# A change to a kernel

A Trainium2 kernel in raw Bass. Each change is traced through the code before it is run; then its result is given, and at the end why.

## The inputs

The reference program's inputs, by name, type and shape:

~~~text
x: float32 [4096, 128]
adj: int32 [4096, 4096]
L0_gnn_w_qkv: float32 [128, 384]
L0_gnn_w_proj: float32 [128, 128]
L0_gnn_b_proj: float32 [128]
L0_gnn_w1: float32 [128, 512]
L0_gnn_b1: float32 [512]
L0_gnn_w2: float32 [512, 128]
L0_gnn_b2: float32 [128]
L0_gnn_g1: float32 [128]
L0_gnn_be1: float32 [128]
L0_gnn_g2: float32 [128]
L0_gnn_be2: float32 [128]
L1_gnn_Wt: float32 [64, 128]
L1_gnn_bt: float32 [64]
L1_gnn_Wa: float32 [1, 64]
L1_gnn_ba: float32 [1]
L1_gnn_Wp: float32 [128, 64]
L1_gnn_bp: float32 [128]
L1_gnn_gamma: float32 [128]
L1_gnn_beta: float32 [128]
~~~

## The kernel

This version passes the check below. Parts that the changes do not touch are left out, as marked.

~~~python
from contextlib import ExitStack
import concourse.bass as bass
from concourse import mybir
F32 = mybir.dt.float32
BF16 = mybir.dt.bfloat16
I32 = mybir.dt.int32
ALU = mybir.AluOpType
ACT = mybir.ActivationFunctionType
AX = mybir.AxisListType
ds = bass.ds
P = 128
D = 128
H, HD = 8, 16
HG = H // 2
CH = 512
# ... lines 16 to 19 left out
HID = 64
# ... lines 21 to 31 left out
def gnn_kernel(nc, x, adj, adj_t, wq_rows, wk_rows, wv, w_proj, b_proj, w1, b1, w2, b2, g1, be1, g2, be2,
               Wt, wt_t, bt, Wa, ba, wp2, bp, gamma, beta, out):
    N = x.shape[0]
    NT, NC = N // P, N // CH
    TLS = 2 * NC * NT
    TILES = NC * NT
    GROUPS = TILES // MGROUP
    SCALE = float(HD) ** -0.5
    m_dram = nc.dram_tensor("mask_t", (NC, P, NT, CH), BF16).ap()
# ... lines 41 to 44 left out
    with ExitStack() as ctx:
        def sb(name, shape, dt):
            return ctx.enter_context(nc.sbuf_tensor(name, shape, dt))
        def sem(name):
            return ctx.enter_context(nc.semaphore(name))
        kq = sb("kq", [P, 10 * N], BF16)
        probs = sb("probs", [P, SLOTS, 2, 2 * CH], F32)
        v_sb = sb("v_sb", [P, NT, H * VW], F32)
# ... lines 53 to 70 left out
        ps = ctx.enter_context(nc.psum_tensor("ps", [P, 8, CH], F32))
        k_pack = kq[:, 0:4 * N].rearrange("p (g i n) -> p g i n", g=2, i=2)
        q_pack = kq[:, 4 * N:10 * N].rearrange("p (g i n) -> p g i n", g=2, i=3)
        edges = kq[:, :].rearrange("p (s t q) -> p s t q", s=5, t=NT // 2)
# ... lines 75 to 116 left out
        bn_made = sem("bn_made")
        var_made = sem("var_made")
        eps_added = sem("eps_added")
        rstd_made, offset_made = sem("rstd_made"), sem("offset_made")
        xn_made = sem("xn_made")
        xT_done = sem("xT_done")
        hT_made = sem("hT_made")
        k_done, q_done, v_done = sem("k_done"), sem("q_done"), sem("v_done")
        k_hi_made, q_hi_made = sem("k_hi_made"), sem("q_hi_made")
        k_rest_made, q_rest_made = sem("k_rest_made"), sem("q_rest_made")
        k_mid_made, q_mid_made = sem("k_mid_made"), sem("q_mid_made")
        k_lo_made, q_lo_made = sem("k_lo_made"), [sem("q_lo_made0"), sem("q_lo_made1")]
        v_made = sem("v_made")
        summed, sq_made = sem("summed"), sem("sq_made")
        heads_made = sem("heads_made")
        norms_done = sem("norms_done")
        bound_step = sem("bound_step")
        bound_turned = sem("bound_turned")
        flag_made = sem("flag_made")
        adj_loaded = [sem(f"adj_loaded{u}") for u in range(2)]
        mask_stored = [sem(f"mask_stored{u}") for u in range(2)]
        mask_made = sem("mask_made")
        cleared = sem("cleared")
        scored = sem("scored")
        premasked = sem("premasked")
        opened = sem("opened")
        exped = sem("exped")
        postmasked = sem("postmasked")
        pv_done = sem("pv_done")
        acc_copied = [sem("acc_copied0"), sem("acc_copied1")]
        acc_stored = sem("acc_stored")
        sums_in, inverted, inverse_stored = sem("sums_in"), sem("inverted"), sem("inverse_stored")
        v_words = v_sb[:, :, :].rearrange("p t k -> p (t k)")
        adj_words = adj_in[:, :, :, :].rearrange("p a t q -> p (a t q)").bitcast(F32)
        eb = taker(adj_words, q_words)
        m_words = m01[:, :, :].rearrange("p s q -> p (s q)").bitcast(F32)
        wb = taker(pool_words, v_words, m_words)
        lb = taker(tail_words)
        w1_sb, w2_sb, wp_sb, wp2_sb = lb(FF), lb(FF // P, D), lb(D), lb(D)
        wt_aug, wt_raw, wa_c = lb(HID + 2), lb(D), lb(1)
        bproj_r, b2_r, bp_r, gamma_r, beta_r = lb(D), lb(D), lb(D), lb(D), lb(D)
        bt_r, wa_r, ba_r = lb(HID + 1), lb(HID), lb(1)
        b1_c, g2_c, be2_c = lb(FF // P), lb(1), lb(1)
        x2_sb = wb(NT, D)
        h3 = wb(NT * 96).bitcast(BF16).rearrange("p (t k) -> p t k", k=3 * HID)
        outs, xr, xb = [eb(2, CH), eb(2, CH)], [eb(SUB, D), eb(SUB, D)], [eb(SUB, D), eb(SUB, D)]
        attT, x1 = [eb(CH), eb(CH)], [eb(SUB, D), eb(SUB, D)]
        x1b, h2, h2T = [eb(SUB, D), eb(SUB, D)], wb(SUB, D), wb(CH)
        ff, hsum, onesf = wb(FF // P, CH), eb(SUB, HID), eb(P)
        bn2, mv2, rstd2 = eb(SUB, 6), eb(SUB, 2), eb(SUB)
        x2, x2T = wb(SUB, D), wb(CH)
        hid, rest_h = wb(SUB, HID + 1), wb(SUB, HID)
        s_row, e1, e0, mx = wb(NT), wb(NT), wb(NT), wb(NT)
        b_sb, s_sb = wb(CH), wb(CH)
        x2c, y, y_out = wb(SUB, D), wb(SUB, D), [wb(SUB, D), wb(SUB, D)]
        csT, csum_w = wb(P), wb(D)
        ybn, ymv, yrs = wb(SUB, 6), wb(SUB, 2), wb(SUB)
        den, aw, ew = wb(SUB), wb(SUB), wb(SUB)
        counts_sb = [wb(MGROUP * CH // 2).bitcast(BF16).rearrange("p (t q) -> p t q", q=CH) for _ in range(2)]
        BANK_A, BANK_B = (0, 3), (1, 4)
        NM = FF // P
        HALF = NT // 2
        ERING = 5
        B_FF, B_OUT, B_ACC, B_TURN, B_HID, B_PROJ = 0, 2, 3, 5, 6, 7
        counted, counts_stored = sem("counted"), sem("counts_stored")
        counts_in = [sem("counts_in0"), sem("counts_in1")]
        tail_in = sem("tail_in")
        acc_in = [sem("acc_in0"), sem("acc_in1")]
        wa_made, wa_copied, bt_step = sem("wa_made"), sem("wa_copied"), sem("bt_step")
        attT_made = sem("attT_made")
        projected = sem("projected")
        xb_made = sem("xb_made")
        x1_made, bn2_made, mv2_made = sem("x1_made"), sem("bn2_made"), sem("mv2_made")
        eps2_added, rstd2_made, x1b_made = sem("eps2_added"), sem("rstd2_made"), sem("x1b_made")
        warmed = sem("warmed")
        h2_made, h2_turned, h2T_made = sem("h2_made"), sem("h2_turned"), sem("h2T_made")
        ff1_done, gelu_made, ff2_done = sem("ff1_done"), sem("gelu_made"), sem("ff2_done")
        x2_made, x2b_made, x2_turned, x2T_made = sem("x2_made"), sem("x2b_made"), sem("x2_turned"), sem("x2T_made")
        hid_done, hid_made, hsum_made = sem("hid_done"), sem("hid_made"), sem("hsum_made")
        h_hi_made, h_rest_made, h_mid_made, h_lo_made = (sem("h_hi_made"), sem("h_rest_made"), sem("h_mid_made"),
# ... lines 197 to 203 stand in the diff
        folded, low_summed, deg_done = sem("folded"), sem("low_summed"), sem("deg_done")
        y_done = sem("y_done")
        den_step, x2c_made, y_step, scaled = sem("den_step"), sem("x2c_made"), sem("y_step"), sem("scaled")
        yr_added, yr_made = sem("yr_added"), sem("yr_made")
        out_made, out_stored = sem("out_made"), [sem("out_stored0"), sem("out_stored1")]
        turns = [0, 2, 1] + list(range(3, 2 * NC))
        def per_row(v, n=D):
            return v.rearrange("p (a d) -> p a d", a=1).to_broadcast([P, SUB, n])
        def by_tile(b, n=D):
            return ps[:, b, 0:SUB * n].rearrange("p (s d) -> p s d", s=SUB)
        def y_bank(s):
            b, at = (B_OUT, s * D) if s < 2 else (B_HID, P + (s - 2) * D)
            return ps[:, b, at:at + D]
        def proj_bank(c):
            return B_PROJ if c > 0 else B_FF + 1
        LOADED = 16 * 4
        def load_sums(sp, c):
            if c >= 2:
                sp.wait_ge(attT_made, c - 1)
                sp.wait_ge(xb_made, c - 1)
            for g in range(2):
                rows_of = a_dram[c, :, g, :].rearrange("(h r) n -> h r n", r=RT)
                sp.dma_start(outs[c % 2][g * HG * HD:(g + 1) * HG * HD, 0, :], rows_of[:, 0:HD, :])\
                    .then_inc(acc_in[c % 2], 16)
            sp.dma_start(outs[c % 2][:, 1, :], inv_dram[c].rearrange("h (a n) -> h a n", a=1).to_broadcast([H, HD, CH]))\
                .then_inc(acc_in[c % 2], 16)
            sp.dma_start(xr[c % 2][:, :, :], x[c * CH:(c + 1) * CH, :].rearrange("(s p) d -> p s d", p=P))\
                .then_inc(acc_in[c % 2], 16)
        def load_head_sums(sp, c):
            sp.wait_ge(acc_stored, 32 * (c + 1))
            if c > 0:
                sp.wait_ge(inverse_stored, 16 * c)
            for g in range(2):
                rows_of = a_dram[c % NC, :, g, :].rearrange("(h r) (s n) -> h r s n", r=RT, s=HD)
                for hh in range(HG):
                    at = (g * HG + hh) * HD
                    sp.dma_start(head_sums[at:at + HD, :], rows_of[hh, HD, :, :]).then_inc(sums_in, 16)
        def store_inverse(sp, c):
            sp.wait_ge(inverted, c + 1)
            sp.dma_start(inv_dram[c % NC].rearrange("h (s n) -> (h s) n", s=HD), head_sums[:, :])\
                .then_inc(inverse_stored, 16)
        def invert(dve, c):
            dve.wait_ge(sums_in, 16 * H * (c + 1))
            nc.vector.reciprocal(head_sums[:, :], head_sums[:, :]).then_inc(inverted, 1)
        def load_edges(sp, i):
            if i >= ERING:
                sp.wait_ge(edges_used, i - ERING + 1)
            j, half = turns[i] // 2, turns[i] % 2
            sp.dma_start(edges[:, i % ERING, :, :], m_dram[j, :, half * HALF:(half + 1) * HALF, :])\
                .then_inc(edges_in[i % ERING], 16)
        def load_counts(sp, j):
            if j >= 2:
                sp.wait_ge(deg_done, j - 1)
            sp.dma_start(counts_sb[j % 2], d_dram[j, :, :, :]).then_inc(counts_in[j % 2], 16)
        def tail_parameters(sp):
            for dst, src in ((w1_sb, w1), (w2_sb[:, :, :], w2.rearrange("(m p) d -> p m d", p=P)),
                             (wp_sb, w_proj), (wp2_sb, wp2), (wt_aug[:, 0:HID], wt_t), (wt_raw[0:HID, :], Wt),
                             (wa_c[0:HID, :], Wa.rearrange("a b -> b a"))):
                sp.dma_start(dst, src).then_inc(tail_in, 16)
            for r, v in ((bproj_r, b_proj), (b2_r, b2), (bp_r, bp), (gamma_r, gamma), (beta_r, beta),
                         (bt_r[:, 0:HID], bt), (wa_r, Wa.rearrange("a b -> (a b)")), (ba_r, ba)):
                sp.dma_start(r, v.rearrange("(a n) -> a n", a=1).to_broadcast([P, v.shape[0]])).then_inc(tail_in, 16)
            for m in range(NM):
                sp.dma_start(b1_c[:, m:m + 1], b1[m * P:(m + 1) * P].rearrange("(p a) -> p a", a=1))\
                    .then_inc(tail_in, 16)
            for dst, src in ((g2_c, g2), (be2_c, be2)):
                sp.dma_start(dst, src.rearrange("(p a) -> p a", a=1)).then_inc(tail_in, 16)
        N_TAIL_IN = 16 * (17 + NM)
        def tail_sync(sp, R, store_counts):
            for u in range(2):
                sp.wait_ge(mask_stored[u], 16 * (GROUPS // 2) * R)
                sp.wait_ge(adj_loaded[u], 16 * (GROUPS // 2) * R)
            sp.wait_ge(inverse_stored, 16 * (NC * R - 1))
            load_sums(sp, 0)
            load_sums(sp, 1)
            store_counts(NC * R - 1)
            for g in range(2):
                sp.wait_ge(acc_copied[g], NC * R)
                sp.dma_start(a_dram[NC - 1, :, g, :], acc_sb[:, g, :]).then_inc(acc_stored, 16)
            load_sums(sp, 2)
            load_head_sums(sp, NC * R - 1)
            sp.wait_ge(scored, TLS * R)
            load_edges(sp, 0)
            load_sums(sp, 3)
            load_edges(sp, 1)
            load_sums(sp, 4)
            store_inverse(sp, NC * R - 1)
            load_sums(sp, 5)
            load_edges(sp, 2)
            load_sums(sp, 6)
            load_edges(sp, 3)
            sp.wait_ge(inverse_stored, 16 * NC * R)
            load_sums(sp, NC - 1)
            load_edges(sp, 4)
            sp.wait_ge(counts_stored, 16 * NC * R)
            load_counts(sp, 0)
            load_counts(sp, 1)
            for n in range(ERING, 2 * NC):
# ... lines 302 to 306 left out
        def tail_gpsimd(pool, R):
            pool.wait_ge(tail_in, N_TAIL_IN)
            pool.wait_ge(scored, TLS * R)
            def input_bias(c):
# ... lines 311 to 313 left out
                nc.gpsimd.tensor_tensor(xb[c % 2], xr[c % 2], per_row(bproj_r), ALU.add).then_inc(xb_made, 1)
# ... lines 315 to 318 left out
            def x1_bias(c):
# ... lines 320 to 324 left out
                nc.gpsimd.tensor_tensor(x1b[c % 2], x1[c % 2], per_row(b2_r), ALU.add).then_inc(x1b_made, 1)
            def x2_bias(c):
                pool.wait_ge(x2_made, c + 1)
                nc.gpsimd.tensor_tensor(x2_sb[:, c * SUB:(c + 1) * SUB, :], x2, per_row(bp_r), ALU.add)\
                    .then_inc(x2b_made, 1)
            def hidden_sum(c):
# ... lines 331 to 335 left out
                nc.gpsimd.tensor_tensor(hsum, hsum, hid[:, :, 0:HID], ALU.add).then_inc(hsum_made, 1)
            def fold_counts(j):
                c = counts_sb[j % 2]
                pool.wait_ge(counts_in[j % 2], 16 * (j // 2 + 1))
                nc.gpsimd.tensor_tensor(c[:, 0:2, :], c[:, 0:2, :], c[:, 2:4, :], ALU.add).then_inc(folded, 1)
                pool.wait_ge(folded, 2 * j + 1)
                nc.gpsimd.tensor_tensor(c[:, 0, :], c[:, 0, :], c[:, 1, :], ALU.add).then_inc(folded, 1)
# ... lines 343 to 361 left out
            for n in range(NC + 1):
                at = slice(0, SUB) if n < NC - 1 else slice(2 * (n - NC + 1), 2 * (n - NC + 1) + 2)
# ... lines 364 to 368 left out
        def tail_scalar(act, R):
# ... lines 370 to 388 left out
            def hidden_high(c):
                act.wait_ge(hid_made, c + 1)
                nc.scalar.activation(h3[:, c * SUB:(c + 1) * SUB, 0:HID], hid[:, :, 0:HID], ACT.Copy)\
                    .then_inc(h_hi_made, 1)
            def hidden_middle(c):
                act.wait_ge(h_rest_made, c + 1)
                nc.scalar.activation(h3[:, c * SUB:(c + 1) * SUB, HID:2 * HID], rest_h, ACT.Copy)\
                    .then_inc(h_mid_made, 1)
            act.wait_ge(wa_made, 1)
            nc.scalar.activation(wt_aug[:, HID:HID + 1], ps[:, B_HID, 0:1], ACT.Copy).then_inc(wa_copied, 1)
# ... lines 399 to 419 left out
            def low_sums(j):
                act.wait_ge(low_summed, j + 1)
                if j > 0:
                    act.wait_ge(s_made, 2 * j)
                nc.scalar.activation(b_sb, ps[:, BANK_B[j % 2], :], ACT.Copy).then_inc(b_copied, 1)
# ... lines 425 to 430 left out
            for j in range(NC):
                low_sums(j)
                if j == 0:
                    act.wait_ge(cs_done, 1)
                    nc.scalar.activation(csT[0:HID, :], ps[0:HID, B_OUT, 0:P], ACT.Copy).then_inc(cs_copied, 1)
# ... lines 436 to 440 left out
        def tail_vector(dve, R, copy_acc):
            dve.wait_ge(tail_in, N_TAIL_IN)
            nc.vector.tensor_tensor(small[:, 0:4, :].rearrange("p a b -> p (a b)"), bt_r[:, 0:HID], wa_r, ALU.mult)\
                .then_inc(bt_step, 1)
            dve.wait_ge(bt_step, 1)
            nc.vector.tensor_reduce(bt_r[:, HID:HID + 1], small[:, 0:4, :], AX.XY, ALU.add).then_inc(bt_step, 1)
            dve.wait_ge(bt_step, 2)
            nc.vector.tensor_tensor(bt_r[:, HID:HID + 1], bt_r[:, HID:HID + 1], ba_r, ALU.add).then_inc(bt_step, 1)
# ... lines 449 to 454 left out
            def first_sum(c):
# ... lines 456 to 459 left out
                    dve.wait_ge(h2_made, c - 1)
                nc.vector.tensor_tensor(x1[c % 2], by_tile(proj_bank(c)), xb[c % 2], ALU.add).then_inc(x1_made, 1)
                dve.wait_ge(x1_made, c + 1)
                for s in range(SUB):
                    last = nc.vector.bn_stats(bn2[:, s, :], x1[c % 2][:, s, :])
                last.then_inc(bn2_made, 1)
                dve.wait_ge(bn2_made, c + 1)
                for s in range(SUB):
                    last = nc.vector.bn_aggr(mv2[:, s, :], bn2[:, s, :])
                last.then_inc(mv2_made, 1)
                dve.wait_ge(mv2_made, c + 1)
                if c >= 1:
                    dve.wait_ge(h2_made, c)
                nc.vector.tensor_scalar(rstd2, mv2[:, :, 1], EPS, None, ALU.add).then_inc(eps2_added, 1)
            def normalise_x1(c):
                dve.wait_ge(rstd2_made, c + 1)
                if c >= 1:
                    dve.wait_ge(h2_turned, c)
                for s in range(SUB):
                    last = nc.vector.tensor_scalar(h2[:, s, :], x1[c % 2][:, s, :], mv2[:, s, 0:1],
                                                   rstd2[:, s:s + 1], ALU.subtract, ALU.mult)
                last.then_inc(h2_made, 1)
            def second_sum(c):
                dve.wait_ge(ff2_done, c + 1)
                dve.wait_ge(x1b_made, c + 1)
                if c >= 1:
                    dve.wait_ge(x2_turned, c)
                    dve.wait_ge(x2b_made, c)
                nc.vector.tensor_tensor(x2, by_tile(B_OUT), x1b[c % 2], ALU.add).then_inc(x2_made, 1)
            def hidden(c):
                dve.wait_ge(hid_done, c + 1)
                dve.wait_ge(bt_step, 3)
                if c >= 1:
                    dve.wait_ge(hsum_made, c)
                    dve.wait_ge(h_lo_made, c)
                nc.vector.tensor_tensor(hid, by_tile(B_HID, HID + 1), per_row(bt_r, HID + 1), ALU.add)\
                    .then_inc(hid_made, 1)
            def hidden_parts(c):
                at = slice(c * SUB, (c + 1) * SUB)
                dve.wait_ge(hid_made, c + 1)
                nc.vector.scalar_tensor_tensor(out=s_row[:, at], in0=hid[:, :, HID], scalar=0.2,
                                               in1=hid[:, :, HID], op0=ALU.mult, op1=ALU.max)
                dve.wait_ge(h_hi_made, c + 1)
                nc.vector.tensor_tensor(rest_h, hid[:, :, 0:HID], h3[:, at, 0:HID], ALU.subtract)\
                    .then_inc(h_rest_made, 1)
            def hidden_low(c):
                at = slice(c * SUB, (c + 1) * SUB)
                dve.wait_ge(h_mid_made, c + 1)
                nc.vector.tensor_tensor(h3[:, at, 2 * HID:3 * HID], rest_h, h3[:, at, HID:2 * HID],
                                        ALU.subtract).then_inc(h_lo_made, 1)
            normalise_att(0)
            for g in range(2):
                copy_acc(NC * R - 1, g)
            first_sum(0)
            normalise_x1(0)
            normalise_att(1)
            for i in range(NC):
                if i + 1 < NC:
                    first_sum(i + 1)
                if i >= 2:
                    hidden_low(i - 2)
                if i + 1 < NC:
                    normalise_x1(i + 1)
                if i + 2 < NC:
                    normalise_att(i + 2)
                if i == 2:
                    invert(dve, NC * R - 1)
                second_sum(i)
                if i >= 1:
                    hidden(i - 1)
                    hidden_parts(i - 1)
            hidden_low(NC - 2)
            hidden(NC - 1)
            hidden_parts(NC - 1)
            hidden_low(NC - 1)
            dve.wait_ge(h_lo_made, NC)
            nc.vector.tensor_scalar(mx, s_row, NEG, None, ALU.max).then_inc(row_step, 1)
            dve.wait_ge(row_step, 1)
            nc.vector.tensor_tensor(e1, s_row, mx, ALU.subtract)
            nc.vector.tensor_scalar(e0, mx, -1.0, NEG, ALU.mult, ALU.add).then_inc(row_step, 1)
# ... lines 540 to 550 stand in the diff
                        .then_inc(s_made, 1)
            def weights(j):
                at = slice(j * SUB, (j + 1) * SUB)
                dve.wait_ge(deg_done, j + 1)
                if j > 0:
                    dve.wait_ge(y_step, 6 * j)
                nc.vector.tensor_tensor(den, ps[:, B_TURN, 0:SUB], e1[:, at], ALU.mult).then_inc(den_step, 1)
                dve.wait_ge(den_step, 4 * j + 1)
                nc.vector.scalar_tensor_tensor(out=den, in0=e0[:, at], scalar=float(N), in1=den,
                                               op0=ALU.mult, op1=ALU.add).then_inc(den_step, 1)
                dve.wait_ge(den_step, 4 * j + 2)
                nc.vector.reciprocal(den, den).then_inc(den_step, 1)
                dve.wait_ge(den_step, 4 * j + 3)
                nc.vector.tensor_tensor(ew, e0[:, at], den, ALU.mult)
                nc.vector.tensor_tensor(aw, e1[:, at], den, ALU.mult).then_inc(den_step, 1)
                dve.wait_ge(den_step, 4 * j + 4)
                if j == 0:
                    dve.wait_ge(csw_made, 1)
                for s in range(SUB):
                    last = nc.vector.scalar_tensor_tensor(out=x2c[:, s, :], in0=csum_w, scalar=ew[:, s:s + 1],
                                                          in1=x2_sb[:, j * SUB + s, :], op0=ALU.mult, op1=ALU.add)
                last.then_inc(x2c_made, 1)
            def residual(j, u):
                dve.wait_ge(x2c_made, j + 1)
                dve.wait_ge(y_done, 2 * j + u + 1)
                if j > 0:
                    dve.wait_ge(out_made, 2 * j - 1 + u)
                for s in range(2 * u, 2 * u + 2):
                    last = nc.vector.scalar_tensor_tensor(out=y[:, s, :], in0=y_bank(s),
                                                          scalar=aw[:, s:s + 1], in1=x2c[:, s, :],
                                                          op0=ALU.mult, op1=ALU.add)
                last.then_inc(y_step, 1)
                dve.wait_ge(y_step, 6 * j + 3 * u + 1)
                for s in range(2 * u, 2 * u + 2):
                    last = nc.vector.bn_stats(ybn[:, s, :], y[:, s, :])
                last.then_inc(y_step, 1)
                dve.wait_ge(y_step, 6 * j + 3 * u + 2)
                for s in range(2 * u, 2 * u + 2):
                    last = nc.vector.bn_aggr(ymv[:, s, :], ybn[:, s, :])
                last.then_inc(y_step, 1)
            def add_eps(j, at):
                dve.wait_ge(y_step, 6 * j + 3 * (at.stop // 2))
                if j > 0:
                    dve.wait_ge(out_made, 2 * j)
                nc.vector.tensor_scalar(yrs[:, at], ymv[:, at, 1], EPS, None, ALU.add).then_inc(yr_added, 1)
            def finish(j, at, n):
                for s in range(at.start, at.stop):
                    last = nc.vector.scalar_tensor_tensor(out=y[:, s, :], in0=y[:, s, :], scalar=ymv[:, s, 0:1],
                                                          in1=gamma_r, op0=ALU.subtract, op1=ALU.mult)
                last.then_inc(scaled, 1)
                dve.wait_ge(scaled, n + 1)
                dve.wait_ge(yr_made, n + 1)
                if j > 1:
                    dve.wait_ge(out_stored[j % 2], 32 * (j // 2))
                for s in range(at.start, at.stop):
                    last = nc.vector.scalar_tensor_tensor(out=y_out[j % 2][:, s, :], in0=y[:, s, :], scalar=yrs[:, s:s + 1],
                                                          in1=beta_r, op0=ALU.mult, op1=ALU.add)
                    if s % 2 == 1:
# ... lines 609 to 625 stand in the diff
            def project(c):
                pe.wait_ge(attT_made, c + 1)
                if c >= 1:
                    pe.wait_ge(x1_made, c)
                else:
                    pe.wait_ge(opened, TLS * R)
                    pe.wait_ge(premasked, 2 * TLS * R)
                if c == 1:
                    pe.wait_ge(acc_copied[1], NC * R)
                for s in range(SUB):
                    last = nc.tensor.matmul(ps[:, proj_bank(c), s * D:(s + 1) * D], attT[c % 2][:, s * P:(s + 1) * P],
                                            wp_sb, start=True, stop=True)
                last.then_inc(projected, 1)
            def turn_h2(c):
                pe.wait_ge(h2_made, c + 1)
                if c >= 1:
                    pe.wait_ge(h2T_made, c)
                for s in range(SUB):
                    last = nc.tensor.transpose(ps[:, B_TURN, s * P:(s + 1) * P], h2[:, s, :], identf[:, :])
                last.then_inc(h2_turned, 1)
            def turn_x2(c):
                pe.wait_ge(x2_made, c + 1)
                if c >= 1:
                    pe.wait_ge(hid_made, c)
                else:
                    pe.wait_ge(wa_copied, 1)
                for s in range(SUB):
                    last = nc.tensor.transpose(ps[:, B_HID, s * P:(s + 1) * P], x2[:, s, :], identf[:, :])
                last.then_inc(x2_turned, 1)
            def ff1(c, ms):
                pe.wait_ge(h2T_made, c + 1)
                for m in ms:
                    if NM * c + m >= 2:
                        pe.wait_ge(gelu_made, NM * c + m - 1)
                    nc.tensor.matmul(ps[:, B_FF + m % 2, :], w1_sb[:, m * P:(m + 1) * P], h2T,
                                     start=True, stop=True).then_inc(ff1_done, 1)
            def ff2(c):
                pe.wait_ge(gelu_made, NM * c + NM)
                if c >= 1:
                    pe.wait_ge(x2_made, c)
                for s in range(SUB):
                    for m in range(NM):
                        last = nc.tensor.matmul(ps[:, B_OUT, s * D:(s + 1) * D],
                                                ff[:, m, s * P:(s + 1) * P], w2_sb[:, m, :],
                                                start=m == 0, stop=m == NM - 1)
                last.then_inc(ff2_done, 1)
            def hidden(c):
                pe.wait_ge(x2T_made, c + 1)
                for s in range(SUB):
                    last = nc.tensor.matmul(ps[:, B_HID, s * (HID + 1):(s + 1) * (HID + 1)],
                                            x2T[:, s * P:(s + 1) * P], wt_aug[:, 0:HID + 1], start=True, stop=True)
                last.then_inc(hid_done, 1)
            products(TLS * R - 4)
            products(TLS * R - 3)
            project(0)
            products(TLS * R - 2)
            products(TLS * R - 1)
            pe.wait_ge(acc_copied[0], NC * R)
            nc.tensor.matmul(ps[:, B_HID, 0:1], wt_raw[0:HID, :], wa_c[0:HID, :], start=True, stop=True)\
                .then_inc(wa_made, 1)
            turn_h2(0)
            for i in range(NC):
                if i + 1 < NC:
                    project(i + 1)
                ff1(i, (0, 1, 2, 3))
                if i >= 1:
                    turn_x2(i - 1)
                ff2(i)
                if i + 1 < NC:
                    turn_h2(i + 1)
                if i >= 1:
                    hidden(i - 1)
            def sums_low(i):
                n = turns[i]
                j, half = n // 2, n % 2
                pe.wait_ge(edges_in[i % ERING], 16 * (i // ERING + 1))
                if half == 0 and j >= 2:
                    pe.wait_ge(b_copied, j - 1)
                for t in range(half * HALF, (half + 1) * HALF):
                    r = (t % 2) * HID
                    last = nc.tensor.matmul(ps[r:r + HID, BANK_B[j % 2], :], h3[:, t, 2 * HID:3 * HID],
                                            edges[:, i % ERING, t % HALF, :], start=t < 2, stop=t >= NT - 2)
                if half == 1:
                    last.then_inc(low_summed, 1)
            def sums_high(i):
                n = turns[i]
                j, half = n // 2, n % 2
                if half == 0 and j >= 2:
                    pe.wait_ge(s_made, 2 * j - 2)
                for t in range(half * HALF, (half + 1) * HALF):
# ... lines 716 to 721 stand in the diff
                for s in range(SUB):
                    last = nc.tensor.matmul(ps[0:HID, B_OUT, 0:P], hsum[:, s, :], onesf,
                                            start=s == 0, stop=s == SUB - 1)
                last.then_inc(cs_done, 1)
            def project_columns():
                pe.wait_ge(cs_copied, 1)
                nc.tensor.matmul(ps[:, B_OUT, P:2 * P], csT[0:HID, :], wp2_sb[0:HID, :], start=True, stop=True)\
                    .then_inc(csw_done, 1)
            def degrees(j):
                pe.wait_ge(folded, 2 * j + 2)
                if j > 0:
                    pe.wait_ge(den_step, 4 * j - 3)
                for s in range(SUB):
# ... lines 735 to 742 stand in the diff
                    elif j == 0:
                        pe.wait_ge(csw_made, 1)
                    else:
                        pe.wait_ge(y_step, 6 * j - 5)
                    for s in range(2 * u, 2 * u + 2):
                        last = nc.tensor.matmul(y_bank(s), s_sb[:, s * P:(s + 1) * P], wp2_sb,
                                                start=True, stop=True)
                    last.then_inc(y_done, 1)
            pe.wait_ge(h_lo_made, NC // 2)
            pe.wait_ge(gelu_made, NM * NC)
            pe.wait_ge(x1_made, NC)
            sums_low(0)
            turn_x2(NC - 1)
            sums_high(0)
            hidden(NC - 1)
            sums_low(1)
            sums_high(1)
            pe.wait_ge(h_lo_made, NC)
            sums_low(2)
            column_sums()
            degrees(0)
            sums_high(2)
            project_columns()
            sums_low(3)
# ... lines 767 to 780 stand in the diff
            gm_used[0] += n
            return pool_words[:, gm_used[0] - n:gm_used[0]]
        gm_adj = gm_part(N).bitcast(I32)
        gm_mask = gm_part(N // 2).bitcast(BF16)
        gm_s = gm_part(N)
        gm_q = gm_part(6 * P // 2).bitcast(BF16).rearrange("p (g i q) -> p g i q", g=2, i=3)
        gm_c = gm_part(2 * H).rearrange("p (a h) -> p a h", h=H)
        gm_c3 = gm_part(2 * H).bitcast(BF16)[:, 0:3 * H].rearrange("p (a h) -> p a h", h=H)
        gm_ct = gm_part(P // 2).bitcast(BF16)
        gm_loaded = sem("gm_loaded")
        gm_converted = sem("gm_converted")
        gm_scored = sem("gm_scored")
        gm_masked = sem("gm_masked")
        gm_maxed = sem("gm_maxed")
        gm_split = sem("gm_split")
        gm_turned = sem("gm_turned")
        gm_copied = sem("gm_copied")
        gm_stored = sem("gm_stored")
        gm_zeroed = sem("gm_zeroed")
        gm_phase = sem("gm_phase")
        def maximum_sync(sp):
            sp.sem_inc(gm_stored, 16)
            with sp.Fori(0, NT) as T:
                sp.wait_ge(gm_stored, 16 * T + 16)
                sp.dma_start(gm_adj, adj[ds(T * P, P), :]).then_inc(gm_loaded, 16)
                sp.wait_ge(gm_copied, T + 1)
                settle(sp)
                sp.dma_start(shift_dram[:, ds(T * P, P)], gm_ct[0:3 * H, :]).then_inc(gm_stored, 16)
            sp.wait_ge(gm_stored, 16 * NT + 16)
            sp.wait_ge(gm_zeroed, 1)
            parts = shift_dram.rearrange("(a h) n -> h a n", a=3)
            for h in range(H):
                row = RT * (h % HG)
                sp.dma_start(q_shift[row:row + 3, h // HG, :], parts[h, :, :]).then_inc(gm_stored, 16)
            sp.wait_ge(gm_stored, 16 * NT + 16 + 16 * H)
        def maximum_none(eng):
            eng.sem_inc(settled, 1)
        def maximum_vector(dve):
            nc.vector.memset(q_shift[:, :, :], 0.0).then_inc(gm_zeroed, 1)
            dve.sem_inc(gm_maxed, 1)
            with dve.Fori(0, NT) as T:
                dve.wait_ge(gm_loaded, 16 * T + 16)
                settle(dve)
                nc.vector.tensor_scalar(gm_mask, gm_adj, 0.0, -BIG, ALU.is_equal, ALU.mult)
                nc.vector.tensor_copy(gm_q, q_pack[:, :, :, ds(T * P, P)]).then_inc(gm_converted, 1)
                dve.wait_ge(gm_converted, T + 1)
                settle(dve)
                for h in range(H):
                    dve.wait_ge(gm_scored, T * H + h + 1)
                    dve.wait_ge(gm_maxed, T * H + h + 1)
                    nc.vector.tensor_tensor(gm_s, ps[:, 0:NC, :].rearrange("p b n -> p (b n)"), gm_mask,
                                            ALU.add).then_inc(gm_masked, 1)
                    dve.wait_ge(gm_masked, T * H + h + 1)
                    nc.vector.tensor_reduce(gm_c[:, 0, h:h + 1], gm_s, AX.X, ALU.max, negate=True)\
                        .then_inc(gm_maxed, 1)
                dve.wait_ge(gm_maxed, T * H + H + 1)
                nc.vector.tensor_copy(gm_c3[:, 0, :], gm_c[:, 0, :]).then_inc(gm_split, 1)
                dve.wait_ge(gm_split, 4 * T + 1)
                nc.vector.tensor_tensor(gm_c[:, 1, :], gm_c[:, 0, :], gm_c3[:, 0, :], ALU.subtract)\
                    .then_inc(gm_split, 1)
                dve.wait_ge(gm_split, 4 * T + 2)
                nc.vector.tensor_copy(gm_c3[:, 1, :], gm_c[:, 1, :]).then_inc(gm_split, 1)
                dve.wait_ge(gm_split, 4 * T + 3)
                nc.vector.tensor_tensor(gm_c3[:, 2, :], gm_c[:, 1, :], gm_c3[:, 1, :], ALU.subtract)\
                    .then_inc(gm_split, 1)
                dve.wait_ge(gm_turned, T + 1)
                nc.vector.tensor_copy(gm_ct[0:3 * H, :], bank16[0][0:3 * H, 0:P]).then_inc(gm_copied, 1)
        def maximum_tensor(pe):
            with pe.Fori(0, NT) as T:
                pe.wait_ge(gm_converted, T + 1)
                settle(pe)
                for h in range(H):
                    g, row = h // HG, slice(RT * (h % HG), RT * (h % HG) + RT)
                    pe.wait_ge(gm_maxed, T * H + h + 1)
                    settle(pe)
                    for kb in range(NC):
                        for i in range(3):
                            last = nc.tensor.matmul(ps[:, kb, :], gm_q[row, g, i, :],
                                                    k_pack[row, g, i % 2, kb * CH:(kb + 1) * CH],
                                                    start=i == 0, stop=i == 2)
# ... lines 861 to 867 left out
        def rows(hh):
            return slice(RT * hh, RT * hh + RT)
        BOUND_STEP = 2 * NT + 8 * 4 * NC + 16
# ... lines 871 to 899 left out
        def _(sp):
# ... lines 901 to 905 left out
            def load_adj(G):
                if G >= 2:
                    sp.wait_ge(mask_made, MGROUP * (G - 1))
                c, t = G * MGROUP // NT % NC, G * MGROUP % NT
                sp.dma_start(adj_in[:, G % 2, :, :], adj_t[c, :, t:t + MGROUP, :]).then_inc(adj_loaded[G % 2], 16)
            def store_mask(G):
                sp.wait_ge(mask_made, MGROUP * (G + 1))
                c, t, at = G * MGROUP // NT % NC, G * MGROUP % NT, (G % 2) * MGROUP
                sp.dma_start(m_dram[c, :, t:t + MGROUP, :], m01[:, at:at + MGROUP, :])\
                    .then_inc(mask_stored[G % 2], 16)
            def store_counts(c):
                sp.wait_ge(counted, 16 * (NT // MGROUP) * (c + 1))
# ... lines 918 to 922 left out
            per_chunk = NT // MGROUP
# ... lines 924 to 980 left out
        def _(pool):
# ... lines 982 to 1012 left out
            def query_low(j, g):
                at = slice(j * CH, j * CH + CH)
# ... lines 1015 to 1017 left out
            def square(j, i):
                at = slice(j * CH, j * CH + CH)
# ... lines 1020 to 1029 left out
            def add_square(j, i):
                pool.wait_ge(sq_made, 4 * j + i + 1)
                nc.gpsimd.tensor_tensor(sq_sum[:, i, :], sq_sum[:, i, :], sq, ALU.add).then_inc(summed, 1)
            norm_steps = [(square, 0, i) for i in range(4)]
            norm_steps += [(f, j, i) for j in range(1, NC) for i in range(4) for f in (square, add_square)]
            def count(G):
                first = G % (NT // MGROUP) == 0
# ... lines 1037 to 1039 left out
                if G > 0 and first:
                    pool.wait_ge(counts_stored, 16 * (G // (NT // MGROUP)))
# ... lines 1042 to 1044 left out
                else:
                    copy = pool.dma_start(counts[:, :, :], m01[:, at:at + MGROUP, :], accum_op=ALU.add)
# ... lines 1047 to 1070 left out
            for k in range(TLS):
# ... lines 1072 to 1084 left out
                m = k - 2 * NT - 4
# ... lines 1086 to 1102 left out
        def _(act):
# ... lines 1104 to 1127 left out
            def query_high(j):
                at = slice(j * CH, j * CH + CH)
# ... lines 1130 to 1133 left out
            def key_middle(j):
                at = slice(j * CH, j * CH + CH)
# ... lines 1136 to 1138 left out
            def query_middle(j):
                at = slice(j * CH, j * CH + CH)
# ... lines 1141 to 1195 left out
        def _(dve):
            def statistics(j):
# ... lines 1198 to 1212 left out
                nc.vector.tensor_scalar(rstd[:, j % 3, :], mv[:, j % 3, :, 1], EPS, None, ALU.add)\
# ... lines 1214 to 1222 left out
            def key_rests(j):
                if j > 0:
                    dve.wait_ge(k_lo_made, 2 * j)
                for g in range(2):
                    b = 2 + g if j == 0 else pair_bank(PREP * (j - 1) + 3, g)
                    dve.wait_ge(k_hi_made, 2 * j + g + 1)
                    nc.vector.scalar_tensor_tensor(out=rest_k[:, g, :], in0=k_hi[:, g, :], scalar=cols[:, 3:4],
                                                   in1=ps[:, b, :], op0=ALU.mult, op1=ALU.add)\
                        .then_inc(k_rest_made, 1)
            def query_rests(j):
                at = slice(j * CH, j * CH + CH)
                for g in range(2):
# ... lines 1235 to 1238 left out
                    nc.vector.scalar_tensor_tensor(out=rest_q[:, g, :], in0=q_pack[:, g, 0, at], scalar=cols[:, 2:3],
                                                   in1=ps[:, b, :], op0=ALU.mult, op1=ALU.add)\
                        .then_inc(q_rest_made, 1)
            def key_low(j, g):
                at = slice(j * CH, j * CH + CH)
                dve.wait_ge(k_mid_made, 2 * j + g + 1)
                nc.vector.scalar_tensor_tensor(out=k_pack[:, g, 1, at], in0=k_pack[:, g, 0, at],
                                               scalar=cols[:, 3:4], in1=rest_k[:, g, :],
                                               op0=ALU.mult, op1=ALU.add).then_inc(k_lo_made, 1)
            def pre_mask(k, hh, n):
# ... lines 1249 to 1255 left out
                nc.vector.scalar_tensor_tensor(out=pr, in0=m.to_broadcast([P, n, CH]), scalar=1.0,
                                               in1=ps[:, b:b + n, :], op0=ALU.subtract, op1=ALU.add)\
                    .then_inc(premasked, 1)
            def copy_acc(c, g):
                dve.wait_ge(pv_done, 2 * NT * (c + 1) - 1 + g)
# ... lines 1261 to 1265 left out
            def masks(k, begin):
                if k >= begin + 2 * NT and k % (2 * NT) == 24:
                    invert(dve, k // (2 * NT) - 1)
                pre_mask(k, 1, 1)
                done = k - LEAD - 1 - 2 * NT + 2
                if done >= begin and done % (2 * NT) < 2:
                    copy_acc(done // (2 * NT), done % (2 * NT))
# ... lines 1273 to 1292 left out
            for a in range(2):
                last = nc.vector.tensor_reduce(cols[:, 2 + a:3 + a],
                                               identf[:, :].rearrange("p (h a d) -> p h a d", h=HG, a=2)[:, :, a, :],
                                               AX.XY, ALU.add, negate=True)
# ... lines 1297 to 1336 left out
        def _(pe):
# ... lines 1338 to 1401 left out
            def scores(k, shifted):
                c, t, g = k // (2 * NT) % NC, k % (2 * NT) // 2, k % 2
                keys, queries = slice(t * P, (t + 1) * P), slice(c * CH, (c + 1) * CH)
                if shifted:
                    pe.wait_ge(mask_made, k // 2 + 1)
                elif k < 2 * NT and k % PREP == 0:
# ... lines 1408 to 1433 left out
            def products(k):
                c, t, g = k // (2 * NT), k % (2 * NT) // 2, k % 2
# ... lines 1436 to 1441 left out
                for hh in range(HG):
                    h = g * HG + hh
                    last = nc.tensor.matmul(ps[RT * hh:RT * hh + VW, 6 + g, :],
                                            v_sb[:, t, h * VW:(h + 1) * VW],
                                            probs[:, k % SLOTS, hh // 2, (hh % 2) * CH:(hh % 2 + 1) * CH],
                                            start=t == 0, stop=t == NT - 1)
# ... lines 1448 to 1485 left out
    for at, name in enumerate(("wq_rows", "wk_rows")):
# ... lines 1487 to 1499 left out
~~~

## The check

Each version is built for the chip and then run in the instruction-level simulator with its race detector on. The run must end, and the outputs must be finite and agree with the reference within bounds. A version can fail by a data race, a semaphore race, a deadlock, NaN or inf, wrong values, a read of memory that it has not written, or a refusal by the build. The simulator fills memory that was never written with NaN and refuses most reads of bytes that still belong to an earlier tile. The race detector takes semaphore waits and drains, with what follows from them, as order. Queue order serves between TensorE's matmuls and transposes, except in the row-tile case below; on another engine it does not order a compute instruction's write after an earlier compute instruction's read, whatever the distance. It also counts as data races, when nothing orders them, two engines on one PSUM bank and 32-partition quadrant, reads included; two matmuls from different row tiles of one tiling mode into one bank and quadrant; and two Pool instructions in which different Q7 cores both read or both write the same 16 partitions, the cores being counted from each operand's start partition. A wait on an engine's compute instruction covers its earlier compute instructions. Most reads of SBUF or PSUM bytes last written under another tensor's name are refused, padding included.

## Change 1, to the kernel above

~~~diff
--- before.py
+++ after.py
@@ -197,7 +197,7 @@
                                                          sem("h_lo_made"))
         hsum_zeroed = sem("hsum_zeroed")
         edges_in = [sem(f"edges_in{u}") for u in range(ERING)]
-        edges_used = sem("edges_used")
+        edges_used, last_summed = sem("edges_used"), sem("last_summed")
         row_step, e_made = sem("row_step"), sem("e_made")
         cs_done, cs_copied, csw_done, csw_made = sem("cs_done"), sem("cs_copied"), sem("csw_done"), sem("csw_made")
         b_copied, s_made = sem("b_copied"), sem("s_made")
@@ -540,11 +540,14 @@
             dve.wait_ge(e_made, 1)
             nc.vector.tensor_tensor(e1, e1, e0, ALU.subtract).then_inc(row_step, 1)
             dve.wait_ge(row_step, 3)
-            def add_parts(j):
-                for u in range(2):
+            def add_parts(j, halves=(0, 1)):
+                for u in halves:
                     at = slice(u * CH // 2, (u + 1) * CH // 2)
                     dve.wait_ge(b_copied, j + 1)
-                    dve.wait_ge(edges_used, turns.index(2 * j + 1) + 1)
+                    if j + 1 < NC:
+                        dve.wait_ge(edges_used, turns.index(2 * j + 1) + 1)
+                    else:
+                        dve.wait_ge(last_summed, u + 1)
                     if j > 0:
                         dve.wait_ge(y_done, 2 * j - 1 + u)
                     nc.vector.tensor_tensor(s_sb[:, at], ps[:, BANK_A[j % 2], at], b_sb[:, at], ALU.add)\
@@ -609,17 +612,17 @@
                         last.then_inc(out_made, 1)
             for j in range(NC):
                 weights(j)
-                add_parts(j)
                 if j + 1 < NC:
+                    add_parts(j)
                     residual(j, 0)
                     residual(j, 1)
                     add_eps(j, slice(0, SUB))
                     finish(j, slice(0, SUB), j)
                 else:
                     for u in range(2):
+                        add_parts(j, (u,))
                         residual(j, u)
                         add_eps(j, slice(2 * u, 2 * u + 2))
-                    for u in range(2):
                         finish(j, slice(2 * u, 2 * u + 2), j + u)
         def tail_tensor(pe, R, products):
             pe.wait_ge(tail_in, N_TAIL_IN)
@@ -716,6 +719,14 @@
                     last = nc.tensor.matmul(ps[:, BANK_A[j % 2], :], h3[:, t, 0:2 * HID],
                                             edges[:, i % ERING, t % HALF, :], start=t == 0, stop=t == NT - 1)
                 last.then_inc(edges_used, 1)
+            def last_high(u, tiles):
+                at = slice(u * CH // 2, (u + 1) * CH // 2)
+                for t in tiles:
+                    slot = (2 * NC - 2 + t // HALF) % ERING
+                    last = nc.tensor.matmul(ps[:, BANK_A[(NC - 1) % 2], at], h3[:, t, 0:2 * HID],
+                                            edges[:, slot, t % HALF, at], start=t == 0, stop=t == NT - 1)
+                    if t == NT - 1:
+                        last.then_inc(last_summed, 1)
             def column_sums():
                 pe.wait_ge(hsum_made, NC)
                 pe.wait_ge(x2_made, NC)
@@ -735,8 +746,8 @@
                     last = nc.tensor.matmul(ps[:, B_TURN, s:s + 1], counts_sb[j % 2][:, 0, s * P:(s + 1) * P],
                                             one_col[:, 0:1], start=True, stop=True)
                 last.then_inc(deg_done, 1)
-            def project_sums(j):
-                for u in range(2):
+            def project_sums(j, halves=(0, 1)):
+                for u in halves:
                     pe.wait_ge(s_made, 2 * j + u + 1)
                     if u == 1 and j > 0:
                         pe.wait_ge(y_step, 6 * j - 2)
@@ -767,14 +778,23 @@
             project_sums(0)
             degrees(1)
             sums_high(3)
-            for j in range(2, NC):
+            for j in range(2, NC - 1):
                 sums_low(2 * j)
                 project_sums(j - 1)
                 sums_high(2 * j)
                 sums_low(2 * j + 1)
                 degrees(j)
                 sums_high(2 * j + 1)
-            project_sums(NC - 1)
+            sums_low(2 * NC - 2)
+            project_sums(NC - 2)
+            sums_low(2 * NC - 1)
+            degrees(NC - 1)
+            pe.wait_ge(s_made, 2 * NC - 4)
+            last_high(0, range(NT))
+            last_high(1, range(HALF))
+            project_sums(NC - 1, (0,))
+            last_high(1, range(HALF, NT))
+            project_sums(NC - 1, (1,))
         block = ctx.enter_context(nc.Block())
         gm_used = [0]
         def gm_part(n):
~~~

### Trace

1. Hunks in the diff's order.
   - Semaphores: `last_summed` is added beside `edges_used`.
   - `add_parts(j, halves=(0, 1))`: DVE, adds `ps[:, BANK_A[j % 2], at]` and `b_sb[:, at]` into `s_sb[:, at]`. For the last j it waits on `last_summed, u + 1` in place of `edges_used`.
   - DVE's final loop: the last j calls `add_parts(j, (u,))`, `residual`, `add_eps`, `finish` per half. The second loop that held `finish` goes.
   - `last_high(u, tiles)`: new PE function, column half `at` of the last chunk's BANK_A, reading `h3` and two `edges` slots.
   - `project_sums(j, halves=(0, 1))`: takes halves.
   - PE schedule: the loop stops at `NC - 1`. The last chunk is written out, its `sums_high` calls replaced by `last_high` pieces.

2. Constants. The calls `load_sums(sp, 6)` and then `load_sums(sp, NC - 1)` point to NC = 8. CH = 512 gives N = 4096, NT = 32, HALF = 16. `turns` is [0, 2, 1, 3, 4, ..., 15], so from index 3 on i equals n. `BANK_A = (0, 3)`, so chunk 7 uses bank 3; `BANK_B[1]` is bank 4.

3. `edges_used`: does a waiter now starve? `sums_high` runs for i = 0 to 13, so the count ends at 14. `add_parts` for j = 6 wants `turns.index(13) + 1` = 14, which is met. `load_edges(15)` wants `15 - 5 + 1` = 11, which is met. Any left-out waiter beyond that cannot be judged; among the printed ones none starves.

4. Edge slots in `last_high`. `slot = (2 * NC - 2 + t // HALF) % ERING` gives (14 + 0) % 5 = 4 for t = 0 to 15 and 15 % 5 = 0 for t = 16 to 31. `load_edges` puts i = 14 in slot 4 and i = 15 in slot 0. `last_high` has no `edges_in` wait of its own, but `sums_low(14)` and `sums_low(15)` stand earlier on the PE queue and wait for `edges_in[i % ERING]` at 16 * 3 for slot 4 (i = 4, 9, 14) and 16 * 4 for slot 0 (0, 5, 10, 15). No later load reuses the slots. The data is there, and `h3` was waited for by `pe.wait_ge(h_lo_made, NC)`.

5. Reuse of bank 3. Chunk 5 used it last for high sums; DVE read it in `add_parts(5)`, which brings `s_made` to 12. `pe.wait_ge(s_made, 2 * NC - 4)` is 12, the value that `sums_high(14)` would have used (`2 * j - 2`, j = 7). The first write is ordered after that read.

6. Accumulation flags. `last_high(0, range(NT))` is a whole group, t = 0 with `start`, t = 31 with `stop`, on columns 0:256. `last_high(1, range(HALF))` then opens a group on columns 256:512 of the same bank. Its `start` clears the bank's written bits on the four quadrants, but the Trainium skill's PSUM page says that only bits are cleared and data stays. Group 0 is finished, so no sum is lost. The second part, `range(HALF, NT)`, has `start=t == 0` false and accumulates. Between the parts `project_sums(7, (0,))` writes `y_bank(0)` and `y_bank(1)`, which lie in `B_OUT` = 2, another bank. The values would be right.

7. Deadlock at the last chunk.
   - PE: `sums_low(14)`, `project_sums(6)`, `sums_low(15)` giving `low_summed` 8, `degrees(7)`, then `last_high(0)` giving `last_summed` 1.
   - ACT: `low_sums(7)` wants `low_summed` 8 and `s_made` 14, from `add_parts(6)`; it gives `b_copied` 8.
   - DVE: `weights(7)` wants `deg_done` 8. `add_parts(7, (0,))` wants `b_copied` 8, `last_summed` 1 and `y_done` 13, the first half of `project_sums(6)`; it gives `s_made` 15.
   - PE: `project_sums(7, (0,))` wants `s_made` 15 and, by the printed branch, `y_step` 6 * 7 - 5 = 37, which `residual(6, 0)`'s first increment reaches. It gives `y_done` 15 for `residual(7, 0)`.
   - Then `last_high(1, range(HALF, NT))` gives `last_summed` 2, and `add_parts(7, (1,))` gives `s_made` 16; `y_step` 40 comes from chunk 6.
   The chain moves. `finish(7, 0:2, 7)` wants `yr_made` 8, after `add_eps` raised `yr_added` to 8; `add_eps` waits `y_step` 42 + 3 = 45, all from `residual(7, 0)`. The GpSimd part for it is left out, but its order of halves is unaltered in the diff.

8. `last_summed`: can different increments meet its waits? PE raises it once after each half, in queue order, and DVE waits 1, then 2. Matmuls complete in program order, so the waits are unambiguous.

9. Is bank 3 shared by DVE and PE at once? After the increment at `t == NT - 1` in `last_high(0, range(NT))`, the next PE instruction is the first of `last_high(1, range(HALF))`, with output `ps[:, BANK_A[(NC - 1) % 2], at]`, that is `ps[:, 3, 256:512]`, on all 128 partitions. `last_high` holds no wait, and none stands between the two calls in the schedule.
   DVE, released by `dve.wait_ge(last_summed, u + 1)` with u = 0, runs `nc.vector.tensor_tensor(s_sb[:, at], ps[:, BANK_A[j % 2], at], ...)`, reading `ps[:, 3, 0:256]` on all partitions. Disjoint columns, yet the same bank and the same four quadrants.

10. Does anything order them? The first PE wait on this read is `pe.wait_ge(s_made, 2 * j + u + 1)` = 15 in `project_sums(NC - 1, (0,))`, after the 16 matmuls for t = 0 to 15. On the other side, DVE waits only for `last_summed` 1, the end of group 0, not for those 16 matmuls. DVE's other waits (`b_copied` 8, `y_done` 13, `deg_done` 8) stem from PE work before `last_high(0)`. The pair is unordered both ways. The Trainium skill's PSUM page says that the hardware raises a collision for two engines on one bank and quadrant even at disjoint columns, and the check counts it as a data race. In the older form DVE read bank 3 only after the whole chunk's sums, so the conflict is new.

11. The second part, t = 16 to 31, follows `s_made` 15, so the read of half 0 is over by then. The read of half 1 follows `last_summed` 2, after the last matmul into bank 3; `project_sums(NC - 1, (1,))` writes `B_HID`, bank 7. Those places are ordered.

12. DVE neighbours in the new loop. `add_parts(7, (1,))` now comes after `finish` of half 0; it writes `s_sb` columns 256:512, whose reader in chunk 6 is covered by `y_done` 14. `add_eps` of half 1 writes `yrs` columns 2:4, disjoint from half 0. Dtypes match those in `sums_high`, and output and moving operand are both cut by `at` to 256 columns, so nothing suggests a refusal by the build.

13. Weighing. No deadlock, stale read or wrong sum was found. The one fault is DVE's read of bank 3, columns 0:256, unordered with PE's sixteen matmuls into columns 256:512. No printed wait separates them on any schedule, so the race detector should report it when chunk 7 is reached. Forecast: a data race, as a PSUM bank conflict.

Verdict before the run: it fails with a data race (chance of passing: 4 in 100).

### Result

The version failed with a data race.

~~~text
PsumBankConflict: PSUM bank conflict (core 0): DVE READ(ps) and the earlier PE WRITE(ps) both use PSUM bank 3, partitions 0-31, and nothing orders them: the earlier instruction is PE instruction #9177 and engine DVE is only synchronized with PE instructions through #9161.
Prior Instruction I-35927 :  PE Matmult out=[dt.float32@ps_set+1792:[[4096, 128], [1, 256]]] in=[dt.bfloat16@kq_set+40704:[[40960, 128], [1, 256]], dt.bfloat16@probs_set+11072:[[24576, 128], [1, 128]]] start_tensor_calc=False stop_tensor_calc=False tile_size=(128, 128) tile_position=(0, 0) 
Current Instruction I-19232 : DVE TensorTensor wait:S[y_done]>=13 out=[dt.float32@v_sb_set+512:[[4352, 128], [1, 256]]] in=[dt.float32@ps_set+1536:[[4096, 128], [1, 256]], dt.float32@v_sb_set:[[4352, 128], [1, 256]]] op=AluOpType.add  update:S[s_made]++1
~~~

## Trying a fix

Steps 9 and 10 found it. Offset 1536 is bank 3, column 0, the DVE read; 1792 is column 256. PE #9161 ends `last_high(0, range(NT))`; #9177, sixteen later, reads slot 4, t = 15. Half 1 needs another bank: `BANK_A[0]`, already freed by the `s_made` 14 wait.

~~~diff
--- before.py
+++ after.py
@@ -551,5 +551,6 @@
                     if j > 0:
                         dve.wait_ge(y_done, 2 * j - 1 + u)
-                    nc.vector.tensor_tensor(s_sb[:, at], ps[:, BANK_A[j % 2], at], b_sb[:, at], ALU.add)\
+                    bank = BANK_A[(j + (u if j + 1 == NC else 0)) % 2]
+                    nc.vector.tensor_tensor(s_sb[:, at], ps[:, bank, at], b_sb[:, at], ALU.add)\
                         .then_inc(s_made, 1)
             def weights(j):
@@ -724,5 +725,5 @@
                 for t in tiles:
                     slot = (2 * NC - 2 + t // HALF) % ERING
-                    last = nc.tensor.matmul(ps[:, BANK_A[(NC - 1) % 2], at], h3[:, t, 0:2 * HID],
+                    last = nc.tensor.matmul(ps[:, BANK_A[(NC - 1 + u) % 2], at], h3[:, t, 0:2 * HID],
                                             edges[:, slot, t % HALF, at], start=t == 0, stop=t == NT - 1)
                     if t == NT - 1:
~~~

Half 0 stays in bank 3 and half 1 moves to bank 0, so the DVE read and the sixteen matmuls no longer meet. Chunk 6 used bank 0 last; `project_sums(NC - 2)` waits for `s_made` 14, after both its reads. Half 1's `start` clears only bank 0, and `last_summed` 2 covers its read. The remaining risk is a left-out ScalarE line that depends on the changed order of `finish`. Chance of passing: 90 in 100.

The patched version passed the check.

The run confirms the cure for the overlap in the simulator; the patched version was not run on a chip. It adds no wait, so PE can still run the first sixteen matmuls of half 1 while DVE reads half 0, and nothing of the change is given up. "Half 1 needs another bank" holds only if that overlap is kept: a wait for `s_made` 15 would also order the pair. The ScalarE risk guessed at left-out lines.

## Why change 1 failed

The rule stands in the check and on the Trainium skill's PSUM page: two engines on one bank and quadrant conflict when nothing orders their accesses, even at disjoint columns. Before the change, one `edges_used` increment after the chunk's last matmul released both reads, so PE had finished with the bank.

A run on a chip could go wrong: the page measures `PSUM_COLLISION`, status 1004 and wrong read data when such accesses overlap in time. This kernel on a chip: not run.

The trace in hindsight. The trace's forecast was right, and by the real cause. Steps 9 and 10 decided it.

Step 11 is false in a detail: it calls `B_HID` bank 7, but `B_FF, B_OUT, B_ACC, B_TURN, B_HID, B_PROJ = 0, 2, 3, 5, 6, 7` makes it bank 6. It is still not bank 3, so the step's conclusion stands.

NC = 8 in step 2 was inferred from the load calls; the `y_done` wait in the message agrees with it. Step 7 leaned on left-out GpSimd lines for `yr_made`. The passing run of the patched version settles the doubts over deadlock and values in the simulator only.

To carry over. When one accumulation over a PSUM bank is split into column halves so that another engine can read the first half early, check which bank the next matmuls write: disjoint columns of one bank and quadrant still conflict unless the two engines' accesses are ordered. A wait between them, or another bank, removes the conflict. Moving a half to another bank needs order after the last access to that bank by another engine, from a new wait or from one already passed on the same queue.
